# A change to a kernel

A Trainium2 kernel in raw Bass. Each change is traced through the code before it is run; then its result is given, and at the end why.

## The inputs

From the reference program:

~~~python
kernel_name = 'mk_decoder_preln_d2_seqx_r8_54b733'
~~~

The reference program's inputs, by name, type and shape:

~~~text
x: float32 [64, 64, 128]
ctx_1024: float32 [64, 64, 128]
mask_1x1xSxS2_bk0: bool [1, 1, 64, 64]
L0_attn_w_dw: float32 [128, 3]
L0_attn_w_pw: float32 [128, 128]
L0_attn_w_qkv: float32 [384, 128]
L0_attn_w_o: float32 [128, 128]
L0_attn_w_gate: float32 [128, 128]
L0_attn_b_gate: float32 [128]
L0_attn_ln_g: float32 [128]
L0_attn_ln_b: float32 [128]
L0_attn_w_moe_gate: float32 [4, 128]
L0_attn_w1: float32 [4, 512, 128]
L0_attn_b1: float32 [4, 512]
L0_attn_w2: float32 [4, 128, 512]
L0_attn_b2: float32 [4, 128]
L0_xattn_g1: float32 [128]
L0_xattn_b1: float32 [128]
L0_xattn_g2: float32 [128]
L0_xattn_b2: float32 [128]
L0_xattn_Wq: float32 [128, 1024]
L0_xattn_Wkv: float32 [128, 2048]
L0_xattn_Wout: float32 [1024, 128]
L0_ffn_router_w: float32 [8, 128]
L0_ffn_rg: float32 [8, 128, 512]
L0_ffn_ru: float32 [8, 128, 512]
L0_ffn_rd: float32 [8, 512, 128]
L0_ffn_sg: float32 [128, 1024]
L0_ffn_su: float32 [128, 1024]
L0_ffn_sd: float32 [1024, 128]
L1_attn_Wq: float32 [128, 128]
L1_attn_bq: float32 [128]
L1_attn_Wk: float32 [128, 128]
L1_attn_bk: float32 [128]
L1_attn_Wv: float32 [128, 128]
L1_attn_bv: float32 [128]
L1_attn_Wo: float32 [128, 128]
L1_attn_bo: float32 [128]
L1_xattn_Wq: float32 [128, 1024]
L1_xattn_Wk: float32 [128, 1024]
L1_xattn_Wv: float32 [128, 1024]
L1_xattn_Wo: float32 [1024, 128]
L1_xattn_rel_bias: float32 [16, 32]
L1_ffn_router_w: float32 [8, 128]
L1_ffn_router_b: float32 [8]
L1_ffn_expert_w: float32 [8, 128, 128]
L1_ffn_expert_b: float32 [8, 128]
~~~

## The kernel

This version passes the check below. Parts that the changes do not touch are left out, as marked.

~~~python
from contextlib import ExitStack
import concourse.bass as bass
from concourse import mybir
import numpy as np
F32 = mybir.dt.float32
U32 = mybir.dt.uint32
U8 = mybir.dt.uint8
ALU = mybir.AluOpType
ACT = mybir.ActivationFunctionType
AX = mybir.AxisListType
P = 128
D = 128
SEQ = 64
NSEQ = 64
TOKENS = NSEQ * SEQ
TILES = TOKENS // P
GT = 4
GROUPS = TILES // GT
GB = GT * P // SEQ
N = GT * P
H = 16
HP = H // 2
DH0 = D // H
# ... lines 24 to 34 left out
QUARTER = P // 4
# ... lines 36 to 45 left out
def over(ap, axis, count):
    shape = list(ap.shape)
    return ap.unsqueeze(axis).broadcast_to(shape[:axis] + [count] + shape[axis:])
def tiles_of(ap):
    return ap.rearrange("p (t n) -> p t n", n=P)
# ... lines 51 to 57 left out
        self.stats = sem(name + "_stats")
        self.var = sem(name + "_var")
        self.rstd = sem(name + "_rstd")
        self.normed = sem(name + "_normed")
def step_of(g, d):
    return g, d
def count(step, per, extra):
    g, d = step
    return per * g + (per * d + extra)
def reach(engine, sem, value):
    if not isinstance(value, int) or value > 0:
        engine.wait_ge(sem, value)
def run_steps(engine, steps, body, depth=2, lead=1):
# ... lines 71 to 81 left out
def later(step, n):
    return step_of(step[0], step[1] + n)
def norm_stats(dve, m, step, src, sem, count_of_norms, before, tiles=2):
# ... lines 85 to 93 left out
def norm_root(pool, m, step, sem, count_of_norms, before, tiles=2):
    pool.wait_ge(sem.var, count(step, count_of_norms, before + 1))
    pool.tensor_tensor(m.rstd[:, 0:tiles], m.var_eps[:, 0:tiles], m.minus_half[:, 0:tiles], ALU.pow).then_inc(sem.rstd, 1)
def norm_apply(dve, m, step, src, dst, sem, count_of_norms, before, tiles=2):
# ... lines 98 to 101 left out
def latent_buffers(nc, m, ctx):
    l = Shared()
    l.SB = 2 * P // SEQ
    l.NORMS = 3
    l.FOLDS = 4
    def sb(name, shape):
        return ctx.enter_context(nc.sbuf_tensor("xa_" + name, shape, F32))
    def sem(name):
        return stage_semaphore(nc, m, "xa_" + name)
# ... lines 111 to 114 left out
    l.ln = NormSemaphores(sem, "ln")
# ... lines 116 to 141 left out
def latent_inputs(act, m, l, step, k, bank):
    NS = 2 * P
# ... lines 144 to 149 left out
def linear_attention(nc, m, latent):
    w = m.w
    J = H // 4
# ... lines 153 to 155 left out
    QUARTERS = P // QUARTER
    QP = HP // QUARTERS
    HALF = P // 2
    ROUNDS = GB // 2
    with ExitStack() as ctx:
        def sb(name, shape):
            return ctx.enter_context(nc.sbuf_tensor("la_" + name, shape, F32))
        def sem(name):
            return stage_semaphore(nc, m, "la_" + name)
# ... lines 165 to 179 left out
        scores = sb("scores", [P, 2, QUARTERS, 2, QP, SEQ])
# ... lines 181 to 193 left out
        FIRST, SECOND, THIRD, FOURTH = (m.bank(n) for n in range(4))
# ... lines 195 to 197 left out
        ln = NormSemaphores(sem, "ln")
        ln2 = NormSemaphores(sem, "ln2")
        zeroed = sem("zeroed")
# ... lines 201 to 208 left out
        v_ready = sem("v_ready")
# ... lines 210 to 221 left out
        scores_done = sem("scores_done")
# ... lines 223 to 254 left out
        with nc.Block() as block:
# ... lines 256 to 272 left out
            def _(pe):
# ... lines 274 to 310 left out
                def score(a, e, rd):
# ... lines 312 to 454 left out
            def _(act):
# ... lines 456 to 479 left out
                def body(a, e, nxt):
# ... lines 481 to 500 left out
                    if a is not None:
                        act.wait_ge(v_done, count(a, 1, 1))
                        for par in range(2):
                            part = slice(SEQ * par, SEQ * par + SEQ)
                            src = FIRST[part].rearrange("p (b j u c) -> p b j u c", b=GB, u=2, c=DH0)
# ... lines 506 to 683 left out
def latent_attention(nc, m, latent):
    w = m.w
    STEPS = TILES // 2
    SB = 2 * P // SEQ
    NS = 2 * P
    KEYS = 2 * SEQ
    UNITS = 8
    UP = HP // 2
    QUARTERS = P // QUARTER
# ... lines 693 to 696 left out
    LAG = 2
    with ExitStack() as ctx:
        def sb(name, shape):
            return ctx.enter_context(nc.sbuf_tensor("xa_" + name, shape, F32))
        def sem(name):
            return stage_semaphore(nc, m, "xa_" + name)
# ... lines 703 to 715 left out
        bank = m.bank
        ATTN_BANK, OUT_BANK, PROJ_BANK, IN_BANK = 2, 4, 5, 7
        ln, kv_turned, kvT_ready = latent.ln, latent.kv_turned, latent.kvT_ready
# ... lines 719 to 723 left out
        q_ready = sem("q_ready")
        scores_done = sem("scores_done")
# ... lines 726 to 736 left out
        x_added = sem("x_added")
# ... lines 738 to 753 left out
        with nc.Block() as block:
# ... lines 755 to 771 left out
            def _(pe):
# ... lines 773 to 793 left out
                def score(step, k, u):
                    seq, half = unit(u)
                    pe.wait_ge(q_ready, count(step, PROJ, UP * half + UP))
                    reach(pe, exp_ready, count(step, UNITS, u - 1))
                    for n in range(UP):
                        head = 2 * (UP * half + n)
                        mm = pe.matmul(bank(u % 2)[:, KEYS * n:KEYS * n + KEYS],
                                       qT[:, k, seq, head:head + 2, :].rearrange("p a q -> p (a q)"),
                                       kvT[:, k, seq, :], start=True, stop=True)
                    mm.then_inc(scores_done, 1)
                def attend(step, k, u):
                    seq, _ = unit(u)
                    pe.wait_ge(probsT_loaded[u % SETS], count(step, 16 * UNITS // SETS, 16 * (u // SETS + 1)))
                    reach(pe, attn_ready, count(step, UNITS, u - 1))
                    pe.matmul(bank(ATTN_BANK + u % 2), kv[:, k, seq, :], probsT[:, u % SETS].rearrange("p g n q -> p n g q"),
                              start=True, stop=True)\
                        .then_inc(attn_done, 1)
# ... lines 811 to 855 left out
                def rows(step, k):
                    act.wait_ge(kv_turned_back, count(step, 1, 1))
                    act.activation(kv[:, k].rearrange("p s d -> p (s d)"), bank(IN_BANK), ACT.Copy).then_inc(kv_ready, 1)
# ... lines 859 to 935 left out
            def _(dve):
                def normed_share(share, part):
                    def rows(t):
                        return m.X[:, bass.ds(count(share, 2, t), 1), :]
# ... lines 940 to 955 left out
                def body(step, k, ahead):
                    share = later(step, -LAG)
                    for s in range(UNITS if ahead >= 0 else 2):
# ... lines 959 to 971 left out
                        if here:
                            scores = bank(s % 2).rearrange("p (h k) -> p h k", k=KEYS)
# ... lines 974 to 998 left out
def route_and_share(nc, m, past):
    w = m.w
    T = TILES
    UNITS = FS * GROUPS
# ... lines 1003 to 1005 left out
    with ExitStack() as ctx:
        def sb(name, shape, dtype=F32):
            return ctx.enter_context(nc.sbuf_tensor("rt_" + name, shape, dtype))
        def sem(name):
            return stage_semaphore(nc, m, "rt_" + name)
# ... lines 1011 to 1031 left out
        bank = m.bank
# ... lines 1033 to 1036 left out
        ln = NormSemaphores(sem, "ln")
# ... lines 1038 to 1314 left out
def run_experts(nc, m):
    HALF = CAP // 2
    UNITS = 2 * FR
    PARTS = 3
    w = m.w
    with ExitStack() as ctx:
        def sb(name, shape):
            return ctx.enter_context(nc.sbuf_tensor("ex_" + name, shape, F32))
        def sem(name):
            return stage_semaphore(nc, m, "ex_" + name)
        gate_w, up_w, down_w = (m.expert_weights[:, :, FR * P * n:FR * P * (n + 1)].rearrange("p k (f c) -> p k f c", c=P)
                                for n in range(3))
        rows = m.expert_rows
# ... lines 1328 to 1331 left out
        bank = m.bank
# ... lines 1333 to 1348 left out
        with nc.Block(no_gpsimd_drain=True) as block:
# ... lines 1350 to 1358 left out
            def _(pe):
                def turn_rows(e, k):
                    pe.wait_ge(loaded[k], count(e, 16, 32 - 16 * k))
                    reach(pe, mid_ready, count(e, UNITS, -2))
                    for c in range(CT):
                        mm = pe.transpose(bank(ROWS_BANK + c // GT)[:, P * (c % GT):P * (c % GT) + P], rows[:, k, c, 0:D],
                                          w["ident"][:])
                    mm.then_inc(turned, 1)
# ... lines 1367 to 1396 left out
            def _(act):
                def rows_turned(e):
                    act.wait_ge(turned, count(e, 1, 1))
                    act.activation(xT[:], slots_of(ROWS_BANK), ACT.Copy).then_inc(xT_ready, 1)
                def results(e, k, c, tiles):
                    act.wait_ge(down_done, count(e, PARTS, c // 2 + 1))
                    act.activation(result[:, k, c:c + tiles].rearrange("p c d -> p (c d)"), down_tiles(c, tiles), ACT.Copy)\
# ... lines 1404 to 1447 left out
def biased_buffers(nc, m, ctx):
    b = Shared()
    INNER_TILES = 2
    def sb(name, shape, dtype=F32):
        return ctx.enter_context(nc.sbuf_tensor("ba_" + name, shape, dtype))
    def sem(name):
        return stage_semaphore(nc, m, "ba_" + name)
# ... lines 1455 to 1460 left out
    b.ln = NormSemaphores(sem, "ln")
# ... lines 1462 to 1469 left out
def causal_attention(nc, m, biased):
    w = m.w
    STEPS = TILES // 2
    NS = 2 * P
    SB = NS // SEQ
    UNITS = 2
# ... lines 1476 to 1478 left out
    J = H // 4
    FJ = D // J
    QUARTERS = P // QUARTER
    QP = HP // QUARTERS
    OFFSETS = 2 * SEQ - 1
    with ExitStack() as ctx:
        def sb(name, shape):
            return ctx.enter_context(nc.sbuf_tensor("ca_" + name, shape, F32))
        def sem(name):
# ... lines 1488 to 1494 stand in the diff
        kbias = sb("kbias", [P, QP])
        qpar = sb("qpar", [P, 2, SB, 2, SEQ])
        kpairs = sb("kpairs", [P, 2, SB, QP, SEQ])
        vheads = sb("vheads", [P, 2, 2, SB, J, FJ])
        probs = sb("probs", [P, 2, 2 * HP, SEQ])
        probsT = sb("probsT", [P, 2, 2, J, P])
        top = sb("top", [P, 2, 2 * HP])
        rden = sb("rden", [P, NS])
        attnT = sb("attnT", [P, NS])
# ... lines 1504 to 1506 left out
        bank = m.bank
        TURN_BANK, ATTN_BANK, QK_BANK, ROW_BANK = 4, 5, 6, 7
        ln = NormSemaphores(sem, "ln")
# ... lines 1510 to 1513 left out
        out_bias_done = sem("out_bias_done")
        out_bias_ready = sem("out_bias_ready")
        gathered = [sem("gathered_%d" % i) for i in range(SETS)]
        combined = sem("combined")
        zeroed = sem("zeroed")
# ... lines 1519 to 1522 left out
        q_ready = sem("q_ready")
        kpairs_ready = sem("kpairs_ready")
        v_done = sem("v_done")
        v_ready = sem("v_ready")
        scores_done = sem("scores_done")
        top_ready = sem("top_ready")
        less_top = sem("less_top")
        exp_ready = sem("exp_ready")
        probs_turned = sem("probs_turned")
        probsT_ready = sem("probsT_ready")
        attn_done = sem("attn_done")
# ... lines 1534 to 1539 stand in the diff
        ctx_turned = sem("ctx_turned")
        ctx_ready = sem("ctx_ready")
        kv_done = sem("kv_done")
        kv_copied = sem("kv_copied")
# ... lines 1544 to 1555 left out
        def has(step, back):
            return not (isinstance(step[0], int) and step[1] < back)
        with nc.Block() as block:
            @block.sync
            def _(sp):
# ... lines 1561 to 1564 left out
                for step in range(STEPS):
# ... lines 1566 to 1571 left out
                sp.wait_ge(combined, STEPS * ADDS)
                for par in range(2):
                    sp.dma_start(m.skewed[par].rearrange("h (r e) -> h r e", e=OFFSETS),
                                 over(by_offset[:, OFFSETS * par:OFFSETS * par + OFFSETS], 1, SEQ)).then_inc(offsets_stored, 16)
# ... lines 1576 to 1583 left out
            def _(pe):
# ... lines 1585 to 1593 left out
                def next_context():
                    for t in range(2):
                        mm = pe.transpose(bank(QK_BANK)[:, P * t:P * t + P], m.C[:, t, :], w["ident"][:])
                    mm.then_inc(ctx_turned, 1)
                def next_keys(n):
                    if n == 0:
                        pe.wait_ge(ctx_ready, 1)
                    reach(pe, kv_copied, n - 1)
                    by_sequence(w["bk"], 4 * n, biased.inT[:, 1, :], next_kv_bank(n)).then_inc(kv_done, 1)
                def next_values(n):
                    if n >= 6:
                        pe.wait_ge(kv_copied, n - 1)
# ... lines 1606 to 1608 left out
                def next_rows():
                    pe.wait_ge(biased.ln.normed, NEXT_NORMS)
                    for t in range(2):
                        mm = pe.transpose(bank(QK_BANK)[:, P * t:P * t + P], biased.xn[:, t, :], w["ident"][:])
                    mm.then_inc(biased.in_turned, 1)
                def next_queries(n):
                    if n == 0:
                        pe.wait_ge(biased.in_ready, 1)
                    if n == 1:
                        pe.wait_ge(less_top, UNITS * STEPS)
                    if n >= 2:
                        pe.wait_ge((biased.proj_even, biased.proj_odd)[n % 2], 1)
                    by_sequence(w["bq"], 4 * n, biased.inT[:, 0, :], next_q_bank(n)).then_inc(biased.proj_done, 1 if n < 3 else 9)
                def next_inputs():
                    pe.wait_ge(biased.ln.normed, 2 * NEXT_NORMS)
                    pe.wait_ge(biased.proj_even, 6)
                    for n in range(2):
                        for t in range(2):
                            src = m.C[:, 2 + t, :] if n else biased.xn[:, t, :]
                            mm = pe.transpose(next_q_bank(0)[:, NS * n + P * t:NS * n + P * t + P], src, w["ident"][:])
                    mm.then_inc(biased.in_turned, 1)
                def turn_rows(step, k):
                    pe.wait_ge(ln.normed, count(step, 2, 2))
                    reach(pe, v_ready, count(step, 4, -4))
# ... lines 1633 to 1643 stand in the diff
                def project_v(step, k):
                    reach(pe, x_added, count(step, 1, -1))
                    for b in range(SB):
                        for up in range(2):
# ... lines 1648 to 1676 stand in the diff
                def attend(step, k, u):
                    pe.wait_ge(probsT_ready, count(step, 2 * UNITS, 2 * u + 2))
                    if u == 0:
                        pe.wait_ge(v_ready, count(step, 4, 4))
                        reach(pe, attn_ready, count(step, 1, 0))
                    for b in range(2):
                        seq = 2 * u + b
                        for part in range(2):
                            at = NS * part + SEQ * seq
                            for par in range(2):
                                for j in range(J):
# ... lines 1688 to 1690 left out
                                                   start=(par == 0), stop=(par == 1))
                    mm.then_inc(attn_done, 1)
                def project(step, ahead):
                    pe.wait_ge(attn_ready, count(step, 1, 1))
                    if ahead >= 1:
# ... lines 1696 to 1751 stand in the diff
                        pe.wait_ge(x_added, count(step, 1, -1))
# ... lines 1753 to 1766 stand in the diff
                pe.wait_ge(kv_copied, 4)
                run_steps(pe, STEPS, body, DEPTH, LEAD)
            @block.scalar
            def _(act):
                act.wait_ge(m.loaded_causal, 16)
                act.wait_ge(spread_bias_ready, 2)
                def rows(step, k):
                    act.wait_ge(hT_turned, count(step, 1, 1))
                    act.activation(hT[:, k, :], bank(ROW_BANK)[:, 0:NS], ACT.Copy).then_inc(hT_ready, 1)
                def copies_q(step, k):
                    act.wait_ge(qk_done, count(step, 1, 1))
                    for par in range(2):
                        act.activation(qpar[:, k, :, par, :], seqs_of(bank(QK_BANK)[:, 0:NS]), ACT.Identity,
                                       bias=qbias[:, par:par + 1], scale=w["parity"][:, par:par + 1]).then_inc(q_ready, 1)
                def copies_k(step, k):
                    for i in range(QP):
                        act.activation(kpairs[:, k, :, i, :], seqs_of(bank(QK_BANK)[:, NS:]), ACT.Identity,
                                       bias=kbias[:, i:i + 1], scale=w["pair_quarter"][:, i:i + 1]).then_inc(kpairs_ready, 1)
                def spread_v(step, k):
                    act.wait_ge(v_done, count(step, 1, 1))
                    for up in range(2):
                        part = slice(SEQ * up, SEQ * up + SEQ)
                        src = bank(ROW_BANK)[part, 0:NS].rearrange("p (n a c) -> p a n c", a=2, c=DH0)
                        out = vheads[part, k, :, :, :, 2 * DH0 * up:2 * DH0 * (up + 1)].rearrange("p a b j f -> p a (b j) f")
                        for par in range(2):
                            act.activation(out[:, par, :, DH0 * par:DH0 * par + DH0], src[:, par], ACT.Copy).then_inc(v_ready, 1)
                def copy_turned(step, u, b):
                    if b == 0:
                        reach(act, attn_done, count(step, UNITS, u - 1))
                    act.wait_ge(probs_turned, count(step, 2 * UNITS, 2 * u + b + 1))
                    act.activation(probsT[:, u, b].rearrange("p j n -> p (j n)"), bank(TURN_BANK), ACT.Copy)\
                        .then_inc(probsT_ready, 1)
                def exp(step, u):
                    act.wait_ge(less_top, count(step, UNITS, u + 1))
                    act.activation(probs[:, u], probs[:, u], ACT.Exp, scale=float(DH0) ** -0.5).then_inc(exp_ready, 1)
                def copy_next_kv(n):
                    act.wait_ge(kv_done, n + 1)
                    act.activation(next_kv(n), next_kv_bank(n), ACT.Copy).then_inc(kv_copied, 1)
                def copy_next_q(n):
                    act.wait_ge(biased.proj_done, n + 1)
                    act.activation(next_q(n), next_q_bank(n), ACT.Copy).then_inc(biased.proj_even, 1 if n < 2 else 5)
                def body(step, k, ahead):
                    here, before = ahead >= 0, has(step, 1)
# ... lines 1810 to 1833 stand in the diff
                    if not here:
# ... lines 1835 to 1849 stand in the diff
                rows(step_of(0, 0), 0)
                copies_q(step_of(0, 0), 0)
                copies_k(step_of(0, 0), 0)
                copy_next_kv(5)
                run_steps(act, STEPS, body, DEPTH, LEAD)
            @block.gpsimd
            def _(pool):
                def weigh(step):
                    weights = m.pair_weights[:, :, 2 * step:2 * step + 2].rearrange("p j t -> p t j")
                    pool.wait_ge(gathered[step % SETS], 16 * (step // SETS + 1))
                    pool.tensor_tensor(got[:, step % SETS], got[:, step % SETS], over(weights, 3, D), ALU.mult)\
# ... lines 1861 to 1866 left out
                    out = m.X[:, 2 * step:2 * step + 2, :]
                    pool.wait_ge(combined, ADDS * step + 2)
                    pool.tensor_tensor(out, out, got[:, step % SETS, :, 0, :], ALU.add).then_inc(combined, 1)
                def combine(step):
# ... lines 1871 to 1876 stand in the diff
                    combine(step)
                    root(step)
                    pool.wait_ge(ln.normed, 2 * step + 2)
# ... lines 1880 to 1890 stand in the diff
            def _(dve):
                def row(step):
                    return lambda t: m.X[:, bass.ds(count(step, 2, t), 1), :]
                def next_tile(first):
# ... lines 1895 to 1908 left out
                def mask_bias():
                    dve.wait_ge(bias_loaded, 32)
                    by_head = m.bias_values[:].rearrange("p (h k) -> p h k", h=HP)
                    dve.scalar_tensor_tensor(out=by_head, in0=by_head,
                                             scalar=DHX ** 0.5, in1=over(mask[:], 1, HP), op0=ALU.mult, op1=ALU.mult).then_inc(bias_step, 1)
                    dve.wait_ge(bias_step, 3)
                    dve.tensor_tensor(biased.bias[:].rearrange("p h (a k) -> p h a k", a=2),
                                      m.bias_values[:].rearrange("p (h k a) -> p h a k", h=HP, a=2),
                                      over(hidden[:].rearrange("p (k a) -> p a k", a=2), 1, HP), ALU.add).then_inc(biased.bias_ready, 1)
                def stats(step):
                    dve.wait_ge(combined, count(step, ADDS, ADDS))
                    norm_stats(dve, m, step, row(step), ln, 1, 0)
                def normed(step):
                    reach(dve, hT_turned, count(step, 1, 0))
                    norm_apply(dve, m, step, row(step), lambda t: xn[:, t, :], ln, 1, 0)
# ... lines 1924 to 1931 stand in the diff
                    dve.tensor_tensor(by_quarter(probs[:, u]), scores, by_quarter(over(top[:, u], 2, SEQ)), ALU.subtract)\
                        .then_inc(less_top, 1)
                def normalise(step, k):
                    dve.wait_ge(attn_done, count(step, UNITS, UNITS))
                    dve.reciprocal(rden[:], bank(ATTN_BANK)[:, NS:]).then_inc(inverse_ready, 1)
# ... lines 1937 to 1942 stand in the diff
                        .then_inc(x_added, 1)
                def body(step, k, ahead):
                    here, before = ahead >= 0, has(step, 1)
                    if not here:
# ... lines 1947 to 1954 stand in the diff
                        scale_mask()
                    if has(step, 2):
                        add(later(step, -2))
                    if ahead >= 2 and before:
                        normed(later(step, 2))
                    if here:
# ... lines 1961 to 1973 stand in the diff
                        mask_bias()
# ... lines 1975 to 1981 stand in the diff
                dve.tensor_scalar(kbias[:], w["pair_quarter"][:], w["c_bias"][:, 1:2], None, ALU.mult).then_inc(spread_bias_ready, 1)
                for first in range(2):
                    stats(step_of(0, first))
                    normed(step_of(0, first))
                run_steps(dve, STEPS, body, DEPTH, LEAD)
                dve.wait_ge(x_added, STEPS)
def biased_attention(nc, m, b, route):
    w = m.w
    STEPS = TILES // 2
    NS = 2 * P
    UNITS = 4
# ... lines 1993 to 1995 left out
    QUARTERS = P // QUARTER
# ... lines 1997 to 2000 left out
    LAG = 2
    with ExitStack() as ctx:
        def sb(name, shape, dtype=F32):
            return ctx.enter_context(nc.sbuf_tensor("ba_" + name, shape, dtype))
        def sem(name):
            return stage_semaphore(nc, m, "ba_" + name)
        bias, xn, inT = b.bias, b.xn, b.inT
        topT = sb("topT", [P, 2, P])
        rows = sb("rows", [P, 2, D])
# ... lines 2010 to 2013 left out
        blocks = sb("blocks", [P, 2, QUARTERS, UH, QUARTER])
        probsT = sb("probsT", [P, UNITS, QUARTERS, UH, QUARTER])
# ... lines 2016 to 2018 left out
        bank = m.bank
        ATTN_BANK, OUT_BANK = 3, 5
        ln, bias_ready, in_turned, in_ready = b.ln, b.bias_ready, b.in_turned, b.in_ready
        proj_done, proj_even, proj_odd = b.proj_done, b.proj_even, b.proj_odd
        rows_ready = sem("rows_ready")
        scores_done = sem("scores_done")
        biased = sem("biased")
        top_ready = sem("top_ready")
        less_top = sem("less_top")
# ... lines 2028 to 2037 left out
        x_added = sem("x_added")
# ... lines 2039 to 2058 left out
        with nc.Block() as block:
            @block.sync
            def _(sp):
                def spread(step, u):
# ... lines 2063 to 2066 left out
                    for seq in range(2):
                        part = slice(SEQ * seq, SEQ * seq + SEQ)
                        sp.dma_start(probsT[part, u].rearrange("p g n q -> p g (n q)"),
                                     m.turned_blocks[u, P * seq:P * seq + P].rearrange("(g k) (h e) -> (k h) g e", g=QUARTERS, h=2))\
# ... lines 2071 to 2077 left out
            def _(pe):
                pe.wait_ge(m.loaded_biased, 32)
                pe.wait_ge(m.loaded_top, 16)
                def turn_inputs(step):
                    pe.wait_ge(ln.normed, count(step, NORMS, NORMS))
# ... lines 2083 to 2105 left out
                def score(step, k, t):
                    copied(pe, step, HEADS_PROJ - 2)
                    copied(pe, step, HEADS_PROJ - 1)
                    reach(pe, biased, count(step, UNITS, 2 * t))
                    at = slice(SEQ * t, SEQ * t + SEQ)
                    for half in range(2):
                        for n in range(UH * half, UH * half + UH):
                            for seq in range(2):
                                part = slice(SEQ * seq, SEQ * seq + SEQ)
                                for par in range(2):
                                    mm = pe.matmul(bank(seq)[SEQ * par:SEQ * par + SEQ, SEQ * n:SEQ * n + SEQ],
                                                   qT[k][part, 2 * n + par, at],
                                                   kT[k][part, 2 * n + par, at].rearrange("p (k h) -> p h k", h=2),
                                                   start=True, stop=True)
                    mm.then_inc(scores_done, 1)
                def attend(step, k, t):
                    copied(pe, step, PROJ - 2)
                    copied(pe, step, PROJ - 1)
                    moved(pe, step, 2 * t, 1)
                    moved(pe, step, 2 * t + 1, 1)
                    reach(pe, attn_ready, count(step, 2, t))
                    for n in range(HP):
                        for par in range(2):
                            head = 2 * n + par
                            for seq in range(2):
                                part = slice(SEQ * seq, SEQ * seq + SEQ)
                                mm = pe.matmul(bank(ATTN_BANK + seq)[DHX * par:DHX * par + DHX, SEQ * n:SEQ * n + SEQ],
                                               v[k][part, t, DHX * head:DHX * head + DHX],
                                               probsT[part, 2 * t + n // UH, 2 * par:2 * par + 2, n % UH], start=True, stop=True)
                    mm.then_inc(attn_done, 1)
# ... lines 2136 to 2143 left out
                def turn_top(top):
                    without_inputs = max(top[0] + top[1] + LAG + 2 - STEPS, 0)
                    pe.wait_ge(ln.normed, count(top, NORMS, NORMS * (LAG + 3) - 2) - 2 * without_inputs)
# ... lines 2147 to 2191 left out
            def _(act):
                def inputs(step):
                    act.wait_ge(in_turned, count(step, 1, 1))
                    act.activation(inT[:].rearrange("p a n -> p (a n)"), proj_bank(0), ACT.Copy).then_inc(in_ready, 1)
# ... lines 2196 to 2285 left out
            def _(dve):
                dve.wait_ge(m.loaded_top, 16)
                dve.wait_ge(bias_ready, 1)
                def row(step):
                    def tile(t):
                        src = later(step, -2 - LAG) if t >= 2 else step
                        if isinstance(step[0], int):
                            src = step_of(0, min(max(src[0] + src[1], 0), STEPS - 1))
                        return m.X[:, bass.ds(count(src, 2, t % 2), 1), :]
                    return tile
                def stats(step):
                    top = later(step, -2 - LAG)
                    if exists(top):
                        dve.wait_ge(x_added, count(top, 1, 1))
                    norm_stats(dve, m, step, row(step), ln, 1, 0, NORMS)
                def normed(step, tiles):
                    top = later(step, -2 - LAG)
                    dve.wait_ge(ln.rstd, count(step, 1, 1))
                    if 0 in tiles:
                        reach(dve, in_turned, count(step, 1, 0))
                    if 2 in tiles and exists(top):
                        reach(dve, top_turned, count(top, 1, 0))
                    for t in tiles:
                        dve.tensor_scalar(xn[:, t, :], row(step)(t), m.mean_var[:, t, 0:1], m.rstd[:, t:t + 1],
                                          ALU.subtract, ALU.mult).then_inc(ln.normed, 1)
# ... lines 2311 to 2327 left out
                def turn(step, u):
                    dve.wait_ge(probs_ready, count(step, UNITS, u + 1))
                    reach(dve, blocks_stored, count(step, 16 * UNITS, 16 * u - 16))
                    reach(dve, attn_done, count(step, 2, u // 2 - 1))
                    dve.transpose(blocks[:, u % 2],
                                  probs[:, u].rearrange("p n b (h k) -> p b h n k", k=QUARTER))\
                        .then_inc(blocks_turned, 1)
# ... lines 2335 to 2382 left out
def top_route(nc, m, ctx):
# ... lines 2384 to 2386 left out
    def sb(name, shape):
        return ctx.enter_context(nc.sbuf_tensor("te_" + name, shape, F32))
# ... lines 2389 to 2397 left out
    def less_top(dve, part):
        at, done = PARTS[part], r.ROUTED * part
# ... lines 2400 to 2403 left out
        at = PARTS[part]
# ... lines 2405 to 2407 left out
        at, done = PARTS[part], r.ROUTED * part
# ... lines 2409 to 2426 left out
    r.less_top, r.exponentials, r.choose = less_top, exponentials, choose
    return r
def top_expert(nc, m, route):
# ... lines 2430 to 2434 left out
    with ExitStack() as ctx:
        def sb(name, shape, dtype=F32):
            return ctx.enter_context(nc.sbuf_tensor("te_" + name, shape, dtype))
        def sem(name):
            return stage_semaphore(nc, m, "te_" + name)
# ... lines 2440 to 2444 left out
        bank = m.bank
        BIAS_BANK = 6
        ln = NormSemaphores(sem, "ln")
# ... lines 2448 to 2454 left out
        bias_added = sem("bias_added")
# ... lines 2456 to 2633 left out
def decoder(nc, dram, out):
    with ExitStack() as ctx:
# ... lines 2636 to 2638 left out
        def sb(name, shape, dtype=F32):
            return ctx.enter_context(nc.sbuf_tensor(name, shape, dtype))
        def sem(name):
            return ctx.enter_context(nc.semaphore(name))
        m.X = sb("X", [P, TILES, D])
        m.C = sb("C", [P, TILES, D])
        m.ps = ctx.enter_context(nc.psum_tensor("ps", [P, 8, 512], F32))
        m.bank = lambda n: m.ps[:, n, :]
# ... lines 2647 to 2825 left out
        rows = 1 if pack == "rows" else P
# ... lines 2827 to 2840 left out
~~~

## The check

Each version is built for the chip and then run in the instruction-level simulator with its race detector on. The run must end, and the outputs must be finite and agree with the reference within bounds. A version can fail by a data race, a semaphore race, a deadlock, NaN or inf, wrong values, a read of memory that it has not written, or a refusal by the build. The simulator fills memory that was never written with NaN and refuses most reads of bytes that still belong to an earlier tile. The race detector takes semaphore waits and drains, with what follows from them, as order. Queue order serves between TensorE's matmuls and transposes, except in the row-tile case below; on another engine it does not order a compute instruction's write after an earlier compute instruction's read, whatever the distance. It also counts as data races, when nothing orders them, two engines on one PSUM bank and 32-partition quadrant, reads included; two matmuls from different row tiles of one tiling mode into one bank and quadrant; and two Pool instructions in which different Q7 cores both read or both write the same 16 partitions, the cores being counted from each operand's start partition. A wait on an engine's compute instruction covers its earlier compute instructions. Most reads of SBUF or PSUM bytes last written under another tensor's name are refused, padding included.

## Change 1, to the kernel above

~~~diff
--- before.py
+++ after.py
@@ -1488,7 +1488,7 @@
             return stage_semaphore(nc, m, "ca_" + name)
         got = sb("got", [P, SETS, 2, 2, D])
         by_offset = sb("by_offset", [HP, 2 * OFFSETS])
-        out_bias = sb("out_bias", [P, NS])
+        bias_rows = sb("bias_rows", [P, D])
         xn = sb("xn", [P, 2, D])
         hT = sb("hT", [P, 2, NS])
         qbias = sb("qbias", [P, 2])
@@ -1534,6 +1534,7 @@
         inverse_ready = sem("inverse_ready")
         attn_ready = sem("attn_ready")
         out_done = sem("out_done")
+        bias_added = sem("bias_added")
         x_added = sem("x_added")
         loaded_mask = sem("loaded_mask")
         bias_step = sem("bias_step")
@@ -1633,11 +1634,9 @@
                     for t in range(2):
                         mm = pe.transpose(bank(ROW_BANK)[:, P * t:P * t + P], xn[:, t, :], w["ident"][:])
                     mm.then_inc(hT_turned, 1)
-                def project_qk(step, k, scored):
+                def project_qk(step, k):
                     pe.wait_ge(hT_ready, count(step, 1, 1))
                     for n in range(2):
-                        if n == 1 and scored is not None:
-                            score_inputs(scored, 1)
                         mm = pe.matmul(bank(QK_BANK)[:, NS * n:NS * n + NS], w["cqk"][:, n, :], hT[:, k, :],
                                        start=True, stop=True)
                     mm.then_inc(qk_done, 1)
@@ -1648,29 +1647,31 @@
                             mm = pe.matmul(bank(ROW_BANK)[SEQ * up:SEQ * up + SEQ, SEQ * b:SEQ * b + SEQ],
                                            hT[:, k, SEQ * b:SEQ * b + SEQ], w["cv"][:, up, :], start=True, stop=True)
                     mm.then_inc(v_done, 1)
-                def score_inputs(step, u):
-                    if u == 0:
-                        pe.wait_ge(q_ready, count(step, 2, 2))
-                        pe.wait_ge(kpairs_ready, count(step, QP, QP))
-                    reach(pe, less_top, count(step, UNITS, u))
-                def score(step, k, u):
+                def score_inputs(step):
+                    pe.wait_ge(q_ready, count(step, 2, 2))
+                    pe.wait_ge(kpairs_ready, count(step, QP, QP))
+                    reach(pe, less_top, count(step, UNITS, 0))
+                def score(step, k):
                     for c in range(4):
                         for g in range(QUARTERS):
                             rows = slice(QUARTER * g, QUARTER * g + QUARTER)
-                            pe.matmul(bank(g)[QUARTER * c:QUARTER * c + QUARTER, 0:NS], w["ident"][rows, rows],
-                                      over(w["causal_bias"][rows, c % 2, :], 1, 2 * QP), start=True, stop=False)
-                    for b in range(2):
+                            pe.matmul(bank(g)[QUARTER * c:QUARTER * c + QUARTER, :], w["ident"][rows, rows],
+                                      over(w["causal_bias"][rows, c % 2, :], 1, SB * QP), start=True, stop=False)
+                    for b in range(SB):
                         for g in range(QUARTERS):
                             rows = slice(QUARTER * g, QUARTER * g + QUARTER)
-                            mm = pe.matmul(bank(g)[:, P * b:P * b + P], qpar[rows, k, 2 * u + b].rearrange("p a q -> p (a q)"),
-                                           kpairs[rows, k, 2 * u + b].rearrange("p i n -> p (i n)"), start=False, stop=(b == 1))
+                            mm = pe.matmul(bank(g)[:, P * b:P * b + P], qpar[rows, k, b].rearrange("p a q -> p (a q)"),
+                                           kpairs[rows, k, b].rearrange("p i n -> p (i n)"),
+                                           start=False, stop=(b == SB - 1))
                     mm.then_inc(scores_done, 1)
-                def turn(step, u, b):
+                def turn(step, u, b, scored_next=None):
                     if b == 0:
                         pe.wait_ge(exp_ready, count(step, UNITS, u + 1))
                     reach(pe, probsT_ready, count(step, 2 * UNITS, 2 * u + b))
                     for j in range(J):
                         at = 2 * QP * j + QP * b
+                        if j == J - 1 and scored_next is not None:
+                            score_inputs(scored_next)
                         mm = pe.transpose(bank(TURN_BANK)[:, P * j:P * j + P],
                                           probs[:, u, at:at + QP, :].rearrange("p a k -> p (a k)"), w["ident"][:])
                     mm.then_inc(probs_turned, 1)
@@ -1696,56 +1697,48 @@
                         pe.wait_ge(hT_ready, count(step, 1, 4))
                     else:
                         pe.wait_ge(v_ready, count(step, 4, 8 if ahead >= -1 else 4))
-                    pe.matmul(bank(ROW_BANK)[:, 0:NS], w["ones"][:], out_bias[:], start=True, stop=False)
                     for t in range(2):
                         mm = pe.matmul(bank(ROW_BANK)[:, P * t:P * t + P], attnT[:, P * t:P * t + P], w["co"][:],
-                                       start=False, stop=(t == 1))
+                                       start=True, stop=True)
                     mm.then_inc(out_done, 1)
                 def body(step, k, ahead):
                     here, before = ahead >= 0, has(step, 1)
-                    if not before or ahead == 0:
-                        score_inputs(step, 0)
+                    if not before:
+                        score_inputs(step)
                     if here:
-                        score(step, k, 0)
+                        score(step, k)
                     if not before:
                         next_values(6)
                         next_values(7)
-                        turn_rows(later(step, 1), 1)
+                    if ahead >= 1:
+                        turn_rows(later(step, 1), 1 - k)
                     if before:
-                        turn(later(step, -1), 1, 0)
-                    if before and not has(step, 2):
-                        turn_rows(later(step, 1), 1 - k)
+                        turn(later(step, -1), 0, 1)
                     if not here:
                         next_queries(1)
                     if has(step, 2):
                         project(later(step, -2), ahead)
                     if before:
+                        turn(later(step, -1), 1, 0)
+                    if not here:
+                        next_queries(2)
+                    if ahead >= 1:
+                        project_qk(later(step, 1), 1 - k)
+                    if before:
                         turn(later(step, -1), 1, 1)
-                        attend(later(step, -1), 1 - k, 0)
-                    if ahead >= 1:
-                        project_qk(later(step, 1), 1 - k, step)
                     if ahead == 0:
                         next_rows()
-                    if not here:
-                        next_queries(2)
-                    if here:
-                        if ahead == 0:
-                            score_inputs(step, 1)
-                        score(step, k, 1)
-                        project_v(step, k)
-                        if not before:
-                            pe.wait_ge(kv_copied, 8)
-                        turn(step, 0, 0)
                     if before:
+                        attend(later(step, -1), 1 - k, 0)
                         attend(later(step, -1), 1 - k, 1)
                     if here:
-                        turn(step, 0, 1)
+                        project_v(step, k)
+                    if not before:
+                        pe.wait_ge(kv_copied, 8)
+                    if here:
+                        turn(step, 0, 0, later(step, 1) if ahead >= 1 else None)
                     if ahead == 0:
                         next_queries(0)
-                    if ahead >= 1:
-                        score_inputs(later(step, 1), 0)
-                    if ahead >= 2 and before:
-                        turn_rows(later(step, 2), k)
                     if not here:
                         next_queries(3)
                         next_inputs()
@@ -1753,14 +1746,14 @@
                         project(later(step, -1), -2)
                 pe.matmul(bank(0)[0:HP, 0:2 * OFFSETS], w["rel_bias"][:], w["distance"][0:64, :], start=True, stop=True)\
                     .then_inc(offsets_done, 1)
-                pe.matmul(bank(1)[0:1, 0:D], w["c_bias"][:, 2:3], w["co"][:], start=True, stop=False)
-                pe.matmul(bank(1)[0:1, 0:D], w["ones"][0:1, 0:1], w["bo"][0:1, :], start=False, stop=True).then_inc(out_bias_done, 1)
+                pe.matmul(bank(1)[:, 0:D], over(w["c_bias"][:, 2], 1, P), w["co"][:], start=True, stop=False)
+                pe.matmul(bank(1)[:, 0:D], w["ones"][0:1, :], w["bo"][0:1, :], start=False, stop=True).then_inc(out_bias_done, 1)
                 next_context()
                 for n in range(4):
                     next_keys(n)
                 next_values(4)
                 turn_rows(step_of(0, 0), 0)
-                project_qk(step_of(0, 0), 0, None)
+                project_qk(step_of(0, 0), 0)
                 next_values(5)
                 pe.wait_ge(offsets_copied, 1)
                 pe.wait_ge(out_bias_ready, 1)
@@ -1810,24 +1803,24 @@
                     if not before:
                         copy_next_kv(6)
                         copy_next_kv(7)
+                    if ahead >= 1:
+                        rows(later(step, 1), 1 - k)
                     if before:
+                        copy_turned(later(step, -1), 0, 1)
                         copy_turned(later(step, -1), 1, 0)
-                        copy_turned(later(step, -1), 1, 1)
-                    if not before:
-                        rows(later(step, 1), 1)
                     if here:
                         exp(step, 0)
+                    if before:
+                        copy_turned(later(step, -1), 1, 1)
                     if ahead >= 1:
                         copies_q(later(step, 1), 1 - k)
-                    if ahead >= 1:
                         copies_k(later(step, 1), 1 - k)
                     if ahead == 0:
                         act.wait_ge(biased.in_turned, 1)
                         act.activation(biased.inT[:, 0, :], bank(QK_BANK)[:, 0:NS], ACT.Copy).then_inc(biased.in_ready, 1)
                     if here:
+                        spread_v(step, k)
                         copy_turned(step, 0, 0)
-                        spread_v(step, k)
-                        copy_turned(step, 0, 1)
                         exp(step, 1)
                     if ahead == 0:
                         copy_next_q(0)
@@ -1835,15 +1828,13 @@
                         copy_next_q(2)
                         act.wait_ge(biased.in_turned, 2)
                         act.activation(biased.inT[:].rearrange("p a n -> p (a n)"), next_q_bank(0), ACT.Copy).then_inc(biased.in_ready, 1)
-                    if ahead >= 2:
-                        rows(later(step, 2), k)
                 act.wait_ge(offsets_done, 1)
                 act.activation(by_offset[:], bank(0)[0:HP, 0:2 * OFFSETS], ACT.Copy).then_inc(offsets_copied, 1)
                 act.wait_ge(ctx_turned, 1)
                 act.activation(biased.inT[:, 1, :], bank(QK_BANK)[:, 0:NS], ACT.Copy).then_inc(ctx_ready, 1)
                 act.wait_ge(out_bias_done, 1)
-                act.wait_ge(zeroed, 2)
-                act.activation(tiles_of(out_bias[0:1, :]), over(bank(1)[0:1, 0:D], 1, 2), ACT.Copy).then_inc(out_bias_ready, 1)
+                act.activation(bias_rows[:], bank(1)[:, 0:D], ACT.Copy).then_inc(out_bias_ready, 1)
+                act.wait_ge(zeroed, 1)
                 for n in range(4):
                     copy_next_kv(n)
                 copy_next_kv(4)
@@ -1871,6 +1862,10 @@
                     weigh(step)
                     pair_sum(step)
                     add_pairs(step)
+                def add_bias(step):
+                    rows = m.X[:, 2 * step:2 * step + 2, :]
+                    pool.wait_ge(ln.normed, 2 * step + 2)
+                    pool.tensor_tensor(rows, rows, over(bias_rows[:], 1, 2), ALU.add).then_inc(bias_added, 1)
                 def root(step):
                     norm_root(pool, m, step_of(0, step), ln, 1, 0)
                 for step in range(2):
@@ -1880,11 +1875,17 @@
                 combine(2)
                 combine(3)
                 root(2)
+                pool.wait_ge(out_bias_ready, 1)
+                add_bias(0)
+                add_bias(1)
                 root(3)
                 for step in range(4, STEPS):
                     pool.wait_ge(ln.normed, 2 * step)
                     combine(step)
+                    add_bias(step - 2)
                     root(step)
+                add_bias(STEPS - 2)
+                add_bias(STEPS - 1)
                 for first in range(2):
                     norm_root(pool, m, step_of(0, first), biased.ln, 1, 0, NEXT_NORMS)
             @block.vector
@@ -1924,8 +1925,9 @@
                 def softmax(step, u):
                     def by_quarter(ap):
                         return ap.rearrange("p (g n) k -> p g n k", g=QUARTERS)
-                    scores = m.ps[:, 0:QUARTERS, 0:NS].rearrange("p g (n k) -> p g n k", k=SEQ)
-                    dve.wait_ge(scores_done, count(step, UNITS, u + 1))
+                    scores = m.ps[:, 0:QUARTERS, NS * u:NS * u + NS].rearrange("p g (n k) -> p g n k", k=SEQ)
+                    if u == 0:
+                        dve.wait_ge(scores_done, count(step, 1, 1))
                     dve.tensor_reduce(top[:, u].rearrange("p (g n) -> p g n", g=QUARTERS), scores, AX.X, ALU.max).then_inc(top_ready, 1)
                     reach(dve, probs_turned, count(step, 2 * UNITS, 2 * u - 2))
                     dve.wait_ge(top_ready, count(step, UNITS, u + 1))
@@ -1937,6 +1939,7 @@
                     dve.wait_ge(inverse_ready, count(step, 1, 1))
                     dve.tensor_tensor(attnT[:], bank(ATTN_BANK)[:, 0:NS], rden[:], ALU.mult).then_inc(attn_ready, 1)
                 def add(step):
+                    dve.wait_ge(bias_added, count(step, 1, 1))
                     dve.wait_ge(out_done, count(step, 1, 1))
                     out = m.X[:, bass.ds(count(step, 2, 0), 2), :]
                     dve.tensor_tensor(out, bank(ROW_BANK)[:, 0:NS].rearrange("p (t n) -> p t n", n=P), out, ALU.add)\
@@ -1947,8 +1950,6 @@
                         copy_next_q(1)
                     if here:
                         softmax(step, 0)
-                    if ahead >= 2 and has(step, 2):
-                        stats(later(step, 2))
                     if not before:
                         stats(later(step, 2))
                     if ahead == 0:
@@ -1961,13 +1962,14 @@
                         softmax(step, 1)
                     if not before:
                         normed(later(step, 2))
-                        stats(later(step, 3))
                     if ahead in (0, 1):
                         next_stats(1 - ahead)
                     if not here:
                         next_normed(1)
                     if before:
                         normalise(later(step, -1), 1 - k)
+                    if ahead >= 3:
+                        stats(later(step, 3))
                     if ahead == 1:
                         next_normed(0)
                     if ahead == 0:
@@ -1975,7 +1977,6 @@
                     if not here:
                         copy_next_q(3)
                         add(later(step, -1))
-                dve.memset(out_bias[:], 0.0).then_inc(zeroed, 1)
                 dve.memset(vheads[:], 0.0).then_inc(zeroed, 1)
                 dve.wait_ge(m.loaded_causal, 16)
                 dve.tensor_scalar(qbias[:], w["parity"][:], w["c_bias"][:, 0:1], None, ALU.mult).then_inc(spread_bias_ready, 1)
~~~

### Trace

1. Hunks in order.
- Buffers: `out_bias` [P,NS] goes, `bias_rows` [P,D] comes. New semaphore `bias_added`.
- PE `project_qk` loses its `scored` argument.
- `score` fills all 512 columns of banks 0-3 once per step. `score_inputs` is once per step and sits inside `turn(step,0,0)`.
- `project` drops the bias matmul in bank 7. The PE body is reordered.
- The preamble bias matmul has 128 output rows in bank 1.
- ACT: `rows(step+1)` moves to the front, the copies move, `zeroed` falls from 2 to 1.
- Pool: `add_bias` on `m.X`.
- DVE: softmax reads columns `NS*u`, waits once on `scores_done`, `add` waits on `bias_added`, `stats(step+3)` moves after `normalise`, one memset goes.

2. Score shapes. SB=4, QP=2, SEQ=64, so the bias operand is 8*64=512 columns, one full bank. The four `start=True` matmuls on quadrants c=0..3 clear and set the bits of bank g. The `start=False` matmuls at b=0..3 cover columns 0-511 and add. The Trainium skill's PSUM page says a matmul without `first_mm` adds where the bit is set. In `score`, bank g is always fed from row tile g, so no two row tiles share a bank there. Unit u reads columns 256u..256u+255, which are b=2u and 2u+1, the old grouping.

3. Can the next score overwrite columns still being read? `score_inputs(s+1)` waits `less_top` at 2s+2, after both subtractions of step s. At u=1 the DVE has no new wait, but `scores_done` at s+1 was passed at u=0 and covers the single score. Is reusing `top[:,1]` ordered after the previous subtraction's read? `scores_done` follows PE's wait on `less_top` 2s, so yes.

4. Turn order on PE: (s-1,0,1), (s-1,1,0), (s-1,1,1), (s,0,0). ACT copies in the same order. Each turn waits `probsT_ready` for all earlier ones: 4s-3, 4s-2, 4s-1, 4s. Bank 4 is therefore free each time. Softmax(s,0) needs `probs_turned` 4s-2, given by turn (s-1,0,1); softmax(s,1) needs 4s, given by (s-1,1,1). Overwriting `probsT[:,0]` at (s,0,0) needs `attn_done` 2s-1, and attend(s-1,0) is earlier on PE. `probsT[:,1]` at (s-1,1,0) needs 2s-2, met in the previous trip.

5. Does the wait inside turn(s,0,0), before transpose j=3, make a cycle? It needs q and k copies of s+1 and softmax(s,1). ACT order is exp(s,0), copy (s-1,1,1), copies of s+1, spread_v(s), then copy_turned(s,0,0). The copies precede the instruction that needs this turn. DVE reaches softmax(s,1) through add(s-2) and normed(s+2), which need project(s-2) and turn_rows(s+1), both earlier on PE. No cycle.

6. Bank 7 over a middle step s=5.
- turn_rows(6) waits `v_ready` 20, spread of step 4.
- project(3) waits `hT_ready` 7, rows(6) on ACT, which is now first in ACT's step 5.
- project_v(5) waits `x_added` 4, add(3).
- At s=0 and s=1 the `x_added` wait is absent. Is rows(s+1)'s read then open? `project_qk(s+1)` waits `hT_ready` s+2 before project_v, which closes it.
- At s=15, project(13) waits `v_ready` 60, spread of 14. At the drain, project(14) waits 64 and project(15) follows `x_added` 15.

7. Other buffers.
- `attnT`: normalise(s-1) writes after add(s-2), which waited `out_done` s-1, so project(s-2) has read it.
- `hT[1-k]`: turn_rows(s+1) is behind project_v(s-1) on PE, and rows waits for it.
- `vheads[k]`: spread_v(s) waits `v_done`, whose matmul follows attend(s-1).
- `qpar` and `kpairs`: `qk_done` for s+1 follows score(s-1) on PE.
- Bank 6: project_qk(s+1) follows `score_inputs(s)`, whose waits cover both copies of s. next_rows at s=15 follows `score_inputs(15)` in turn(14,0,0).

8. Bias value. The lhsT `over(w["c_bias"][:, 2], 1, P)` is [128,128] with a repeated column, so every output row is c_bias·co. The second matmul adds ones[0:1,:]ᵀ·bo to all 128 rows. `w["ones"]` was a full 128-row stationary operand in the old bias matmul. A repeated step in a stationary operand: the Trainium skill gives a range of column steps for fast weight load that includes 0, and no ban. ACT reads bank 1 and writes all of `bias_rows`; PE waits `out_bias_ready` before its steps. The bank behind `next_kv_bank` is left out. Keys 0 and 1 could already run against ACT's row-0 read, and keys 2 onward wait for copies that ACT makes after the bias copy.

9. Pool `add_bias(s)`: is X still needed unbiased? It waits `ln.normed` 2s+2, so stats and both normed tiles are done. The same wait orders it after `combine(s)` through DVE's `combined` wait. `bias_rows` is guarded by `out_bias_ready`. `add(s)` waits `bias_added` s+1. All operands start at partition 0 in SBUF, legal for Pool. Each of the 16 steps is added once: 0, 1, then 2..13 in the loop, then 14 and 15. The next stage's statistics use sums after `x_added`.

10. Pool against DVE. At s=0 DVE does stats(2), normed(2), stats(3); Pool does root(2), add_bias(0), add_bias(1), root(3). At s=1: normed(3), then stats(4), which needs combine(4), which waits `ln.normed` 8, met by normed(3). At s=12 stats(15) needs combine(15) waiting 30, given by normed(14) in the same DVE body before it. normed(15) is at s=13. Pool's add_bias(13) precedes root(15) and needs only 28. No cycle, and `m.mean_var` is rewritten only after the preceding normed.

11. Does `ahead >= 3` hold in every needed trip? The body of `run_steps` and the values of DEPTH and LEAD are left out. If `ahead` counts remaining steps, stats(3)..stats(15) come once each from s=0..12. A value capped below 3 in a rolled loop would starve normed, but no printed line shows a cap.

12. Drain. PE: turn(15,0,1), next_queries(1) behind `less_top` 32, project(14), turn(15,1,0), next_queries(2) behind copy_next_q(0), turn(15,1,1). ACT's copy_next_q(0) follows exp(15,1), needing softmax(15,1) only. copy_next_q(2) comes after the three turned copies, and PE waits for it only in next_inputs. DVE's copy_next_q(1) has its query before project(14). Closed. `zeroed` 1 is reached by the remaining `vheads` memset, and `spread_v` is behind it.

13. Weighing: no printed line leaves a race, a cycle or a wrong value. The riskiest new access is Pool's in-place write of `m.X`, closed by `pool.wait_ge(ln.normed, 2 * step + 2)` and by DVE's `bias_added` wait. The remaining doubt is the unseen `ahead` value and the preamble banks. The forecast is a pass.

Verdict before the run: it passes the check (chance of passing: 80 in 100).

### Result

The version passed the check. It also gave the right result on a Trainium2 chip.

## Why change 1 passed

A near version failed with a data race:

~~~text
PsumBankConflict: PSUM bank conflict (core 0): DVE READ(ps) and the earlier PE WRITE(ps) both use PSUM bank 0, partitions 0-31, and nothing orders them: the earlier instruction is PE instruction #4184 and engine DVE is only synchronized with PE instructions through #4179.
Prior Instruction I-7964 :  PE Matmult out=[dt.float32@ps_set+384:[[4096, 128], [1, 128]]] in=[dt.float32@ca_kpairs_set+384:[[1024, 32], [1, 128]], dt.float32@ca_qpar_set+384:[[1024, 32], [1, 128]]] start_tensor_calc=False stop_tensor_calc=True tile_size=(32, 128) tile_position=(0, 0) 
[cut]
~~~

From that version to this one (the hunks that bear on the fault; 12 others are left out):

~~~diff
--- before.py
+++ after.py
@@ -1658,14 +1658,12 @@
                             pe.matmul(bank(g)[QUARTER * c:QUARTER * c + QUARTER, :], w["ident"][rows, rows],
                                       over(w["causal_bias"][rows, c % 2, :], 1, SB * QP), start=True, stop=False)
-                    for u in range(UNITS):
-                        for b in range(2):
-                            for g in range(QUARTERS):
-                                rows = slice(QUARTER * g, QUARTER * g + QUARTER)
-                                at = NS * u + P * b
-                                mm = pe.matmul(bank(g)[:, at:at + P], qpar[rows, k, 2 * u + b].rearrange("p a q -> p (a q)"),
-                                               kpairs[rows, k, 2 * u + b].rearrange("p i n -> p (i n)"),
-                                               start=False, stop=(u == 1 and b == 1))
-                        mm.then_inc(scores_done, 1)
-                def turn(step, u, b):
+                    for b in range(SB):
+                        for g in range(QUARTERS):
+                            rows = slice(QUARTER * g, QUARTER * g + QUARTER)
+                            mm = pe.matmul(bank(g)[:, P * b:P * b + P], qpar[rows, k, b].rearrange("p a q -> p (a q)"),
+                                           kpairs[rows, k, b].rearrange("p i n -> p (i n)"),
+                                           start=False, stop=(b == SB - 1))
+                    mm.then_inc(scores_done, 1)
+                def turn(step, u, b, scored_next=None):
                     if b == 0:
                         pe.wait_ge(exp_ready, count(step, UNITS, u + 1))
@@ -1930,5 +1927,6 @@
                         return ap.rearrange("p (g n) k -> p g n k", g=QUARTERS)
                     scores = m.ps[:, 0:QUARTERS, NS * u:NS * u + NS].rearrange("p g (n k) -> p g n k", k=SEQ)
-                    dve.wait_ge(scores_done, count(step, UNITS, u + 1))
+                    if u == 0:
+                        dve.wait_ge(scores_done, count(step, 1, 1))
                     dve.tensor_reduce(top[:, u].rearrange("p (g n) -> p g n", g=QUARTERS), scores, AX.X, ALU.max).then_inc(top_ready, 1)
                     reach(dve, probs_turned, count(step, 2 * UNITS, 2 * u - 2))
~~~

Change 1 puts both softmax units of a step in one bank per quarter: columns 0-255 for u=0, 256-511 for u=1. DVE reads columns 0-255 while columns 256-511 belong to the same bank, so it must not start before PE has finished all 512. In this version `mm.then_inc(scores_done, 1)` stands after the whole `for b in range(SB)` loop, and softmax waits `count(step, 1, 1)` at u=0. That one wait covers both units. The way back is closed by `reach(pe, less_top, count(step, UNITS, 0))` in `score_inputs`, before the next score.

The near version incremented inside `for u in range(UNITS)` and DVE waited for `u + 1`. Its message fits: the PE write at `ps_set+384` is `at = NS * u + P * b` with u=1, b=1, g=0, and `stop_tensor_calc=True` agrees. DVE is synchronized through #4179, the last matmul of u=0. Four matmuls of u=1, b=0 follow, then #4184. The DVE read is likely the u=0 `tensor_reduce`; the message does not name it.

The rule, from the check's text and the Trainium skill's PSUM page: two engines may not be on one bank and 32-partition quadrant unordered, even at disjoint columns. This version also gave the right result on the chip; the near version on a chip is not run.

The trace in hindsight. The forecast was right. Step 3 decided it in part: `less_top` at 2s+2 closes the next score, and `scores_done` is said to cover "the single score". It asked this only for u=1 and for the next step. It never asked whether the u=0 read could meet PE's writes to columns 256-511 of the same bank, the near version's fault. Step 13 ranked the Pool write of `m.X` as riskiest instead. Steps 8, 11 and 12 leaned on left-out lines: the bank of `next_kv_bank`, the body of `run_steps`, the body of DVE's `copy_next_q`. The pass settles those doubts for the simulator, and the correct chip run fits it.

To carry over. When a matmul group is widened so that two units share a PSUM bank, check that the reader's wait covers the last matmul into that whole bank, since disjoint columns do not separate TensorE from VectorE.
